# A change to a kernel

A Trainium2 kernel in raw Bass. Each change is traced through the code before it is run; then its result is given, and at the end why.

## The inputs

From the reference program:

~~~python
kernel_name = 'mk_xattn_ffn_d2_seqx_r4_d12f69'
~~~

The reference program's inputs, by name, type and shape:

~~~text
x: float32 [8, 256, 512]
ctx_2048: float32 [8, 256, 512]
L0_xattn_time_decay: float32 [512]
L0_xattn_time_first: float32 [512]
L0_ffn_sw1: float32 [256, 512]
L0_ffn_swg: float32 [256, 512]
L0_ffn_sw2: float32 [512, 256]
L0_ffn_rw1: float32 [16, 256, 128]
L0_ffn_rwg: float32 [16, 256, 128]
L0_ffn_rw2: float32 [16, 128, 256]
L0_ffn_Wg: float32 [16, 512]
L0_ffn_Wdown: float32 [128, 512]
L0_ffn_Wup: float32 [512, 128]
L0_ffn_biases: float32 [16]
L1_xattn_Wh: float32 [4, 128, 128]
L1_xattn_wg_w: float32 [512, 512]
L1_xattn_wo_w: float32 [512, 512]
L1_xattn_gn_gamma: float32 [512]
L1_xattn_gn_beta: float32 [512]
L1_ffn_Wsh_up: float32 [2, 512, 256]
L1_ffn_Wsh_down: float32 [2, 256, 512]
L1_ffn_Wrt_up: float32 [16, 512, 256]
L1_ffn_Wrt_down: float32 [16, 256, 512]
L1_ffn_W_router: float32 [512, 16]
~~~

## The kernel

This version passes the check below. Parts that the changes do not touch are left out, as marked.

~~~python
from contextlib import ExitStack
import concourse.bass as bass
from concourse import mybir
F32 = mybir.dt.float32
F32R = mybir.dt.float32r
BF16 = mybir.dt.bfloat16
I32 = mybir.dt.int32
U32 = mybir.dt.uint32
ALU = mybir.AluOpType
ACT = mybir.ActivationFunctionType
AX_X = mybir.AxisListType.X
P = 128
B, S, D = 8, 256, 512
T = B * S
NT = T // P
GT = 4
GW = GT * P
NG = NT // GT
KD = D // P
# ... lines 20 to 25 left out
LN_EPS = 1e-5
NEVER = -1e38
class Ticks:
    def __init__(self, sem, base=0):
        self.sem, self.base, self.n = sem, base, 0
    def tick(self, ins):
        ins.then_inc(self.sem, 1)
        self.n += 1
        return self.base + self.n
# ... lines 35 to 40 left out
class Memory:
    def __init__(self, nc, ctx):
        self.nc, self.ctx, self.sems = nc, ctx, []
    def sb(self, name, shape, dtype=F32):
        return self.ctx.enter_context(self.nc.sbuf_tensor(name, shape, dtype))
    def pair(self, name, shape):
        return self.sb(name + "_hi", shape, F32R), self.sb(name + "_lo", shape, F32R)
    def bank(self, name, dtype=F32):
        return self.ctx.enter_context(self.nc.psum_tensor(name, [P, 512], dtype))
    def sem(self, name):
        self.sems.append(self.ctx.enter_context(self.nc.semaphore(name)))
        return self.sems[-1]
def wait_count(eng, sem, count):
    if not isinstance(count, int) or count > 0:
        eng.wait_ge(sem, count)
def wait_alone(eng, sem, count, passed):
    if not isinstance(count, int) or count > 0:
        eng.wait_ge(sem, count)
        if not isinstance(count, int):
            eng.sem_inc(passed, 1)
# ... lines 61 to 74 left out
def mix_stage(nc, kept, io):
# ... lines 76 to 82 left out
    with ExitStack() as ctx:
        mem = Memory(nc, ctx)
        sb, sem = mem.sb, mem.sem
        front = mem.pair("w_front", [P, KD, C_ALL])
        raw = sb("w_raw", [P, 2, C_ROUTE + E0])
        shared_down = mem.pair("w_shared_down", [P, HJ, D])
# ... lines 89 to 98 left out
        xn = sb("xn", [P, GT, D])
# ... lines 100 to 115 left out
        cut = sb("cut", [P, NT, E0])
        top8 = sb("top8", [P, NT, TOP0])
        prob_sum = sb("prob_sum", [P, NT])
        gate_t = xn[0:E0]
# ... lines 120 to 132 left out
        stats_ready, meanvar_ready, rstd_ready, vareps_ready, normed, turned = (
            [sem(f"{name}_{which}") for which in range(2)]
            for name in ("stats_ready", "meanvar_ready", "rstd_ready", "vareps_ready", "normed", "turned"))
# ... lines 136 to 146 left out
        block = ctx.enter_context(nc.Block())
        def act_read(g, fill):
            return g * len(ACT_READS) + ACT_READS.index(fill) + 1
        def dve_read(g, fill):
            return g * len(DVE_READS) + DVE_READS.index(fill) + 1
        weight_parts = [(front[0][:, k, 0:C_ROUTE + E0], front[1][:, k, 0:C_ROUTE + E0], C_ROUTE + E0) for k in range(KD)]
        weight_parts += [(shared_down[0][:, j, :], shared_down[1][:, j, :], D) for j in range(HJ)]
# ... lines 154 to 161 left out
        def _(sp):
            x_in = io["x"].rearrange("(n p) d -> p n d", p=P)
            ctx_in = io["ctx_t"].rearrange("(c p) t -> p c t", p=P)
            for g in range(NG):
                sp.dma_start(kept.x[:, g * GT:(g + 1) * GT, :], x_in[:, g * GT:(g + 1) * GT, :]
                             ).then_inc(x_loaded, 16)
                if g == 0:
                    sp.wait_ge(x_loaded, 16)
                    for slot in range(2):
                        sp.dma_start(ctx_t[:, slot], ctx_in[:, :, slot * GW:(slot + 1) * GW]
                                     ).then_inc(ctx_loaded, 16)
                        sp.wait_ge(ctx_loaded, 16 * slot + 16)
                sp.wait_ge(x_loaded, 16 * g + 16)
            with sp.Fori(2, NG) as g:
                sp.wait_ge(v_ready, g * KD - KD)
                sp.dma_start(ctx_t[:, g % 2], ctx_in[:, :, bass.ds(g * GW, GW)]).then_inc(ctx_loaded, 16)
                wait_alone(sp, ctx_loaded, g * 16 + 16, kept.passed)
            sp.wait_ge(gate_t_ready, NG)
            sp.dma_start(kept.gate_dram.rearrange("e (g t) -> e g t", g=NG), gate_t).then_inc(gate_stored, 16)
            sp.wait_ge(gate_stored, 16)
        @block.gpsimd
        def _(pool):
            pool.memset(kept.ones[:, :], 1.0).then_inc(set_pool, 1)
            pool.memset(minus_half[:, :], -0.5).then_inc(set_pool, 1)
            pool.wait_ge(set_pool, 1)
            pool.affine_select(out=kept.ident[:, :], in_=kept.ones[:, :], pattern=[[-1, P]],
                               compare_op=ALU.is_equal, fill=0.0, base=0,
                               channel_multiplier=1).then_inc(set_pool, 1)
            pool.wait_ge(set_pool, 3)
            def rstds(g, norm):
                wait_alone(pool, meanvar_ready[norm], g * GT + GT, kept.passed)
                pool.tensor_scalar(vareps[:, norm], meanvar[:, norm, :, 1], LN_EPS, None, ALU.add
                                   ).then_inc(vareps_ready[norm], 1)
                pool.wait_ge(vareps_ready[norm], g + 1)
                wait_count(pool, normed[norm], g * GT)
                pool.tensor_tensor(rstd[:, norm], vareps[:, norm], minus_half[:, :], ALU.pow).then_inc(rstd_ready[norm], 1)
# ... lines 198 to 259 left out
        def _(act):
# ... lines 261 to 267 left out
            def keys(g):
                for i in range(GT):
                    act.wait_ge(turned[0], g * GT + i + 1)
# ... lines 271 to 282 left out
            def second_norm(g):
                for i in range(GT):
                    act.wait_ge(turned[1], g * GT + i + 1)
# ... lines 286 to 290 left out
            def turned_logit_and_latent(g):
# ... lines 292 to 295 left out
                act.activation(kept.latent[:, bass.ds(g * GW, GW)], out_bank[2][:, :], ACT.Copy).then_inc(read_act, 1)
# ... lines 297 to 334 left out
        def _(dve):
# ... lines 336 to 343 left out
            def statistics(g, which):
                if which == 0:
                    wait_alone(dve, x_loaded, g * 16 + 16, kept.passed)
                else:
                    wait_alone(dve, y_added, g * KD + KD, kept.passed)
                for i in range(GT):
                    dve.bn_stats(stats[:, which, i, :], kept.x[:, g * GT + i, :]).then_inc(stats_ready[which], 1)
                for i in range(GT):
                    wait_alone(dve, stats_ready[which], g * GT + i + 1, kept.passed)
                    dve.bn_aggr(meanvar[:, which, i, :], stats[:, which, i, :]).then_inc(meanvar_ready[which], 1)
            def normed_row(g, which, i):
                dve.wait_ge(rstd_ready[which], g + 1)
                if which == 0:
                    wait_count(dve, turned[1], (g - 2) * GT + i + 1)
                    wait_count(dve, turned[0], (g - 1) * GT + i + 1)
                elif is_last(g):
                    dve.wait_ge(turned[1], (g - 1) * GT + i + 1)
                else:
                    dve.wait_ge(turned[0], (g + 1) * GT + i + 1)
                dve.tensor_scalar(xn[:, i, :], kept.x[:, g * GT + i, :], meanvar[:, which, i, 0:1],
                                  rstd[:, which, i:i + 1], ALU.subtract, ALU.mult).then_inc(normed[which], 1)
# ... lines 365 to 367 left out
            def keys_are_there(g):
                mixed.base, mixed.n = g * DVE_MIX, 0
# ... lines 370 to 456 left out
            def hidden(g, j):
                routed.base, routed.n = g * DVE_MOE, j
# ... lines 459 to 473 left out
            def group(mix, moe):
                mix(statistics, 0)
                moe(statistics, 1)
                for i in range(GT):
                    mix(normed_row, 0, i)
                for i in range(GT):
                    moe(normed_row, 1, i)
# ... lines 481 to 508 left out
        def _(pe):
            pe.wait_ge(set_pool, 3)
            def turn(g, which):
                for i in range(GT):
# ... lines 513 to 524 left out
                    for c in range(KD):
                        done = pe.transpose(turn_bank[i % 2][:, c * P:(c + 1) * P], xn[:, i, c * P:(c + 1) * P],
                                            kept.ident[:, :])
                    done.then_inc(turned[which], 1)
            def turn_y(g, c):
                pe.wait_ge(y_ready, g * KD + c + 1)
                wait_count(pe, y_added, g * KD + c - 1)
                for i in range(GT):
                    done = pe.transpose(y_bank[c % 2][:, i * P:(i + 1) * P], num[:, c % 2, i * P:(i + 1) * P],
                                        kept.ident[:, :])
# ... lines 535 to 541 left out
            def logits_and_latent(g):
# ... lines 543 to 547 left out
                wait_alone(pe, read_dve, g * len(DVE_READS) - 1, kept.passed)
                for i in range(GT):
                    done = pe.transpose(out_bank[1][:, i * E0:(i + 1) * E0], logit_t[:, i * P:(i + 1) * P],
                                        kept.ident[0:E0, 0:E0])
# ... lines 552 to 580 left out
            def turn_gates(g):
                if is_last(g):
                    pe.wait_ge(y_added, NG * KD)
                    pe.wait_ge(lo_ready, NG * GT)
                    for n in range(NG):
                        pe.wait_ge(gate_ready, 1 if n < NG - 1 else 2)
                        for i in range(GT):
                            done = pe.transpose(gate_bank[n][0:E0, i * P:(i + 1) * P], cut[:, n * GT + i, :],
                                                kept.ident[:, :])
# ... lines 590 to 605 left out
    for sem in sems:
        pool.sem_clear(sem)
def latent_moe_stage(nc, kept, io):
# ... lines 609 to 612 left out
    with ExitStack() as ctx:
        mem = Memory(nc, ctx)
        sb, sem = mem.sb, mem.sem
# ... lines 616 to 637 left out
        block = ctx.enter_context(nc.Block())
# ... lines 639 to 644 left out
        def _(sp):
            load(sp, 0, 0)
            load(sp, 0, 1)
            with sp.Fori(1, E0 // 2) as pair:
                e = 2 * pair
                for i in range(2):
                    wait_alone(sp, w_lo, e + i - 1, kept.passed)
                    wait_alone(sp, hid_ready, (e + i - 1) * HALVES, kept.passed)
                    load(sp, e, i)
        @block.gpsimd
        def _(pool):
            pool.memset(zeros[:, :], 0.0).then_inc(zeros_set, 1)
            clear(pool, kept.finished)
            def pair_of_experts(e):
                for m in range(2 * HALVES):
                    n = e * HALVES + m
                    i, g = m // HALVES, m % HALVES // HJ
                    if m % HALVES == 0:
                        pool.wait_ge(gates_loaded[i], e * 8 + 16)
                    pool.wait_ge(prod_ready, n + 1)
                    wait_count(pool, hid_lo, n - 3)
                    pool.tensor_tensor(hid[:, m % 4], prod[:, m % 2], gates[:, i, g * GW:(g + 1) * GW],
                                       ALU.mult).then_inc(hid_ready, 1)
            pair_of_experts(0)
            with pool.Fori(1, E0 // 2) as pair:
                e = 2 * pair
                pair_of_experts(e)
        @block.scalar
        def _(act):
            for g in range(NG):
                part = slice(g * GW, (g + 1) * GW)
                act.activation(latp[0][:, part], kept.latent[:, part], ACT.Copy).then_inc(lat_hi, 1)
# ... lines 677 to 698 left out
            for g in range(NG):
                act.activation(kept.latent[:, g * GW:(g + 1) * GW], acc[g][:, :], ACT.Copy).then_inc(acc_read, 1)
        @block.vector
        def _(dve):
            for g in range(NG):
                part = slice(g * GW, (g + 1) * GW)
                dve.wait_ge(lat_hi, g + 1)
                dve.tensor_tensor(latp[1][:, part], kept.latent[:, part], whole(latp[0][:, part]),
# ... lines 707 to 777 left out
class Split:
# ... lines 779 to 784 left out
        _, hi, _, width = self.parts[n]
# ... lines 786 to 788 left out
        for n, (src, hi, _, width) in enumerate(self.parts):
# ... lines 790 to 798 left out
    def on_pool(self, pool, parts):
        for n in parts:
            _, hi, lo, _ = self.parts[n]
            pool.wait_ge(self.hi_ready, n + 1)
            pool.tensor_tensor(lo, self.raw_part(n), whole(hi), ALU.subtract).then_inc(self.lo_ready, 1)
class Norm:
    def __init__(self, mem, name, eps, passed):
        self.eps, self.passed = eps, passed
# ... lines 807 to 812 left out
        self.half_set, self.vareps_ready = mem.sem(name + "_half_set"), mem.sem(name + "_vareps_ready")
        self.rstd_ready, self.normed = mem.sem(name + "_rstd_ready"), mem.sem(name + "_normed")
    def pool_start(self, pool):
        pool.memset(self.minus_half[:, :], -0.5).then_inc(self.half_set, 1)
        pool.wait_ge(self.half_set, 1)
    def on_pool(self, pool, n):
        wait_alone(pool, self.meanvar_ready, n * GT + GT, self.passed)
        pool.tensor_scalar(self.vareps[:, :], self.meanvar[:, :, 1], self.eps, None, ALU.add).then_inc(self.vareps_ready, 1)
        pool.wait_ge(self.vareps_ready, n + 1)
        wait_count(pool, self.normed, n * GT)
# ... lines 823 to 832 stand in the diff
                          ALU.subtract, ALU.mult).then_inc(self.normed, 1)
def query_stage(nc, kept, io):
    FILLS = 2 * KD
    with ExitStack() as ctx:
        mem = Memory(nc, ctx)
        sb, sem = mem.sb, mem.sem
        w_up, w_head, w_gate = mem.pair("w_up0", [P, D]), mem.pair("w_head", [P, D]), mem.pair("w_ogate", [P, KD, D])
        split = Split(mem, "query_w",
                      [(io["wup_t"], w_up[0][:, :], w_up[1][:, :], D),
                       (io["heads"].rearrange("h p e -> p h e"), w_head[0][:, :], w_head[1][:, :], D)]
                      + [(io["wg"][k * P:(k + 1) * P, :], w_gate[0][:, k], w_gate[1][:, k], D) for k in range(KD)])
        norm = Norm(mem, "query_norm", LN_EPS, kept.passed)
        accp = mem.pair("accp", [P, GW])
        xn = sb("xn2", [P, GT, D])
# ... lines 847 to 852 left out
        turned, hi_ready, lo_ready = sem("turned2"), sem("xn2t_hi"), sem("xn2t_lo")
        filled, read = sem("filled2"), sem("read2")
        block = ctx.enter_context(nc.Block())
# ... lines 856 to 858 left out
        def _(pool):
            norm.pool_start(pool)
            clear(pool, kept.finished)
            split.on_pool(pool, range(1))
            norm.on_pool(pool, 0)
            split.on_pool(pool, range(1, len(split.parts)))
            norm.on_pool(pool, 1)
            with pool.Fori(2, NG) as g:
                norm.on_pool(pool, g)
        @block.sync
        def _(sp):
            split.load(sp)
            sp.dma_start(kept.head_raw[:, :].rearrange("p (h e) -> p h e", h=KD), io["heads"].rearrange("h p e -> p h e")
                         ).then_inc(kept.head_loaded, 16)
            sp.dma_start(kept.ctx_raw[:, :], io["ctx_t"][0:P, :]).then_inc(kept.ctx_loaded, 16)
        @block.scalar
        def _(act):
            def sums(g):
                wait_count(act, row_filled, g * GT)
                act.activation(accp[0][:, :], kept.latent[:, bass.ds(g * GW, GW)], ACT.Copy).then_inc(acc_hi, 1)
            def turned_rows(g):
                for i in range(GT):
                    act.wait_ge(turned, g * GT + i + 1)
                    act.activation(xnt[0][:, g % 2, :, i * P:(i + 1) * P], by_chunk(turn_bank[i % 2][:, :]),
                                   ACT.Copy).then_inc(hi_ready, 1)
            def outputs(g, fills):
                part = bass.ds(g * GW, GW)
                for m in fills:
                    act.wait_ge(filled, g * FILLS + m + 1)
                    out = kept.queries[:, m, part] if m < KD else kept.ogate[:, m - KD, part]
                    act.activation(out, out_bank[m % 4][:, :], ACT.Copy if m < KD else ACT.Relu).then_inc(read, 1)
            split.on_scalar(act, range(1))
            sums(0)
            split.on_scalar(act, range(1, len(split.parts)))
# ... lines 893 to 902 left out
        def _(dve):
            def rows(g):
                dve.wait_ge(acc_hi, g + 1)
                dve.tensor_tensor(accp[1][:, :], kept.latent[:, bass.ds(g * GW, GW)], whole(accp[0][:, :]),
                                  ALU.subtract).then_inc(acc_lo, 1)
                for i in range(GT):
# ... lines 909 to 911 left out
                    if i > 0:
                        wait_alone(dve, row_added, g * GT + i, kept.passed)
                        norm.stats_on_vector(dve, g, i - 1, kept.x[:, g * GT + i - 1, :])
                wait_alone(dve, row_added, g * GT + GT, kept.passed)
                norm.stats_on_vector(dve, g, GT - 1, kept.x[:, g * GT + GT - 1, :])
                norm.meanvar_on_vector(dve, g)
                for i in range(GT):
                    wait_count(dve, turned, (g - 1) * GT + i + 1)
                    norm.rows_on_vector(dve, i, kept.x[:, g * GT + i, :], xn[:, i, :])
# ... lines 921 to 929 left out
        def _(pe):
            pe.wait_ge(split.lo_ready, 1)
# ... lines 932 to 937 left out
            def turns(g):
                for i in range(GT):
                    pe.wait_ge(norm.normed, g * GT + i + 1)
                    wait_count(pe, lo_ready, g * GT + i - 1)
                    for c in range(KD):
                        done = pe.transpose(turn_bank[i % 2][:, c * P:(c + 1) * P], xn[:, i, c * P:(c + 1) * P],
                                            kept.ident[:, :])
                    done.then_inc(turned, 1)
            def outputs(g, fills):
                pe.wait_ge(lo_ready, g * GT + GT)
                pe.wait_ge(split.lo_ready, len(split.parts))
# ... lines 949 to 970 left out
def attention_stage(nc, kept, io):
    H2 = S // 2
    MASKED = S + H2
    with ExitStack() as ctx:
        mem = Memory(nc, ctx)
        sb, sem = mem.sb, mem.sem
        mask = sb("mask", [P, KD, MASKED])
        w_raw, ctx_raw = kept.head_raw, kept.ctx_raw
        w_all = mem.pair("head_w_all", [P, D])
# ... lines 980 to 1000 left out
        block = ctx.enter_context(nc.Block())
# ... lines 1002 to 1004 left out
        def _(sp):
            sp.dma_start(mask[:, :, :], io["mask"]).then_inc(mask_loaded, 16)
            with sp.Fori(1, KD) as h:
                sp.wait_ge(ctx_lo, h * NG)
                sp.dma_start(ctx_raw[:, :], io["ctx_t"][bass.ds(h * P, P), :]).then_inc(ctx_loaded, 16)
        @block.gpsimd
        def _(pool):
            pool.memset(attp[0][:, 1, 0:H2].bitcast(F32), 1.0)
            pool.memset(attp[1][:, 1, 0:H2].bitcast(F32), 0.0).then_inc(ones_set, 1)
            pool.wait_ge(w_hi, 1)
            pool.tensor_tensor(w_all[1][:, :], w_raw[:, :], whole(w_all[0][:, :]), ALU.subtract).then_inc(w_lo, 1)
            pool.wait_ge(w_lo, 1)
            def place_weights(h):
                wait_count(pool, key_filled, h * NG)
                for n in range(2):
                    pool.tensor_copy(w_head[n][:, :], whole(w_all[n][:, bass.ds(h * P, P)])).then_inc(w_slot, 1)
            place_weights(0)
            with pool.Fori(1, KD) as h:
                place_weights(h)
        @block.scalar
        def _(act):
# ... lines 1026 to 1042 left out
            def queries(h):
                wait_count(act, scored, h * 2)
                for g in range(NG):
                    act.activation(queryp[0][:, part(g)], kept.queries[:, h, part(g)], ACT.Copy).then_inc(query_hi, 1)
# ... lines 1047 to 1054 left out
            def outputs(h):
                act.wait_ge(query_lo, h * NG + NG)
                for n in range(4):
                    s, half = n // 2, n % 2
                    act.wait_ge(o_filled, h * 4 + n + 1)
                    act.activation(kept.queries[:, h, :].rearrange("p (b s d) -> p b s d", s=2, d=P)[:, 4 * half:4 * half + 4, s, :],
                                   o_bank[n % 2][:, :].rearrange("p (b d) -> p b d", b=4), ACT.Copy).then_inc(o_read, 1)
            def head(h, more):
                values(h)
                if more:
                    ctx_parts(h + 1)
                    read_keys(h + 1)
                    queries(h + 1)
                outputs(h)
            ctx_parts(0)
            queries(0)
# ... lines 1071 to 1076 left out
        def _(dve):
# ... lines 1078 to 1091 left out
            def queries(h):
                for g in range(NG):
                    dve.wait_ge(query_hi, h * NG + g + 1)
                    dve.tensor_tensor(queryp[1][:, part(g)], kept.queries[:, h, part(g)], whole(queryp[0][:, part(g)]),
# ... lines 1096 to 1118 left out
            def head(h, more):
# ... lines 1120 to 1124 left out
                if more:
                    split_keys(h + 1)
                    queries(h + 1)
            dve.wait_ge(mask_loaded, 16)
            ctx_parts(0)
            queries(0)
# ... lines 1131 to 1136 left out
        def _(pe):
# ... lines 1138 to 1145 left out
            def head(h, more):
                for g in range(NG):
                    pe.wait_ge(keys_read, h * NG + g + 1)
                    wait_count(pe, value_lo, h * NG + g - 1)
                    for i in range(GT):
                        col = g * GW + i * P
                        done = pe.transpose(value_bank[g % 2][:, i * P:(i + 1) * P], keys[:, col:col + P], kept.ident[:, :])
# ... lines 1153 to 1178 left out
def output_stage(nc, kept, io):
    GN_EPS = 1e-3
    with ExitStack() as ctx:
        mem = Memory(nc, ctx)
        sb, sem = mem.sb, mem.sem
        w_out = mem.pair("w_out", [P, KD, D])
        split = Split(mem, "out_w", [(io["wo"][k * P:(k + 1) * P, :], w_out[0][:, k], w_out[1][:, k], D) for k in range(KD)])
        norm = Norm(mem, "out_norm", GN_EPS, kept.passed)
        gamma_beta = sb("gamma_beta", [P, 2, KD])
        yn = sb("yn", [P, GT, D])
# ... lines 1189 to 1194 left out
        turned, y_read, z_ready, z_hi, z_lo = sem("turned4"), sem("y_read"), sem("z_ready"), sem("z_hi"), sem("z_lo")
        row_filled, row_added = sem("row4_filled"), sem("row4_added")
        block = ctx.enter_context(nc.Block())
        def out_row(g, i):
            return kept.queries[:, :, bass.ds(g * GW + i * P, P)]
        @block.gpsimd
        def _(pool):
            norm.pool_start(pool)
            norm.on_pool(pool, 0)
            split.on_pool(pool, range(len(split.parts)))
            norm.on_pool(pool, 1)
            with pool.Fori(2, NG) as g:
                norm.on_pool(pool, g)
        @block.sync
        def _(sp):
            split.load(sp)
        @block.scalar
        def _(act):
            act.dma_start(gamma_beta[:, :, :], io["gamma_beta"]).then_inc(small_loaded, 16)
            split.on_scalar(act, range(len(split.parts)))
            act.wait_ge(small_loaded, 16)
            def gated(g, slot):
                for c in range(KD):
                    n = g * KD + c
                    act.wait_ge(turned, n + 1)
                    wait_count(act, z_ready, n - 1)
                    act.activation(yt[:, c % 2], turn_bank[c][:, :], ACT.Identity, scale=gamma_beta[:, 0, c:c + 1],
                                   bias=gamma_beta[:, 1, c:c + 1]).then_inc(y_read, 1)
                    act.wait_ge(z_ready, n + 1)
                    if c == 0:
                        wait_count(act, row_filled, g * GT - GT)
                    act.activation(zp[slot][0][:, c], z[:, c % 2], ACT.Copy).then_inc(z_hi, 1)
            for g in range(NG):
                gated(g, g % 2)
        @block.vector
        def _(dve):
            def norms(g):
                for i in range(GT):
                    norm.stats_on_vector(dve, g, i, out_row(g, i))
                norm.meanvar_on_vector(dve, g)
                wait_count(dve, turned, g * KD)
                for i in range(GT):
                    norm.rows_on_vector(dve, i, out_row(g, i), yn[:, i, :].rearrange("p (h d) -> p h d", h=KD))
# ... lines 1238 to 1250 left out
            def step(g, slot):
                norms(g + 1)
                gated(g, slot)
                rows(g - 1)
            norms(0)
            norms(1)
# ... lines 1257 to 1263 left out
        def _(pe):
            def turns(g):
                pe.wait_ge(norm.normed, g * GT + GT)
                for c in range(KD):
                    wait_count(pe, y_read, (g - 1) * KD + c + 1)
                    for i in range(GT):
                        done = pe.transpose(turn_bank[c][:, i * P:(i + 1) * P], yn[:, i, c * P:(c + 1) * P], kept.ident[:, :])
                    done.then_inc(turned, 1)
            def rows(g):
                pe.wait_ge(split.lo_ready, KD)
                pe.wait_ge(z_lo, g * KD + KD)
                for i in range(GT):
                    wait_count(pe, row_added, g * GT - GT + i + 1)
                    for k in range(KD):
                        done = product(pe, row_bank[i][:, :], [x[:, k, i * P:(i + 1) * P] for x in zp[g % 2]],
                                       [w[:, k] for w in w_out], first=(k == 0), last=(k == KD - 1))
                    done.then_inc(row_filled, 1)
            turns(0)
            for g in range(NG):
                if g + 1 < NG:
                    turns(g + 1)
                rows(g)
def router_stage(nc, kept, io):
    NH = 2 * HID // P
    with ExitStack() as ctx:
        mem = Memory(nc, ctx)
        sb, sem = mem.sb, mem.sem
        w_route, w_up, w_down = mem.pair("w_route", [P, KD, P]), mem.pair("w_shup", [P, KD, D]), mem.pair("w_shdown", [P, NH, D])
        split = Split(mem, "shared_w",
                      [(io["w_router"].rearrange("(k p) e -> p k e", p=P), w_route[0][:, :, 0:E1], w_route[1][:, :, 0:E1], KD * E1)]
                      + [(io["wsh_up"][k * P:(k + 1) * P, :], w_up[0][:, k], w_up[1][:, k], D) for k in range(KD)]
                      + [(io["wsh_down"][j * P:(j + 1) * P, :], w_down[0][:, j], w_down[1][:, j], D) for j in range(NH)])
        norm = Norm(mem, "route_norm", LN_EPS, kept.passed)
        xn = sb("xn3", [P, GT, D])
# ... lines 1298 to 1313 left out
        base = sb("base", [P, NT, E1])
# ... lines 1315 to 1318 left out
        lane_hot = split.raw[:, 0:4, :].rearrange("p n m -> p (n m)").bitcast(BF16).rearrange("p (c j l) -> p c j l", c=2, j=NT)
# ... lines 1320 to 1326 left out
        row_stored = [sem(f"row5_stored{i}") for i in range(GT)]
        turned, hi_ready, lo_ready = sem("turned5"), sem("xn3t_hi"), sem("xn3t_lo")
# ... lines 1329 to 1334 left out
        block = ctx.enter_context(nc.Block())
# ... lines 1336 to 1348 left out
        def _(sp):
            rows = kept.xn_dram.rearrange("(n p) d -> p n d", p=P)
            with sp.Fori(0, NG) as g:
                for i in range(GT):
                    sp.wait_ge(norm.normed, g * GT + i + 1)
                    sp.dma_start(rows[:, bass.ds(g * GT + i, 1), :].rearrange("p n d -> p (n d)"), xn[:, i, :]
                                 ).then_inc(row_stored[i], 16)
            for i in range(GT):
                sp.wait_ge(row_stored[i], 16 * NG)
        @block.gpsimd
        def _(pool):
            norm.pool_start(pool)
            for tile, pattern, base_value, per_partition in (
                    (expert_no[:, :], [[1, E1]], 0, 0), (slot_no[:, :], [[1, SLOTS]], 0, 0),
                    (lane_no[:, :], [[1, P]], 0, 0), (tile_ends[:, :], [[P, NT + 1]], 0, 0),
                    (tile_no[:, :], [[1, NT]], 0, 0), (row_no[:, :], [[1, 1]], 0, 1)):
                pool.iota(tile, pattern, base=base_value, channel_multiplier=per_partition,
                          allow_small_or_imprecise_dtypes=True)
            pool.memset(keep[:, :, :], 1.0)
            pool.memset(all_ones[:, :], 1.0).then_inc(set_pool, 1)
            pool.wait_ge(set_pool, 1)
            pool.memset(keep[:, :, 0:1], 0.0)
            pool.affine_select(out=before_me[:, :], in_=kept.ones[:, :], pattern=[[1, P]], compare_op=ALU.is_gt,
                               fill=0.0, base=0, channel_multiplier=-1).then_inc(set_pool, 1)
            norm.on_pool(pool, 0)
            split.on_pool(pool, range(1))
            norm.on_pool(pool, 1)
            split.on_pool(pool, range(1, 1 + KD))
            norm.on_pool(pool, 2)
            split.on_pool(pool, range(1 + KD, len(split.parts)))
            norm.on_pool(pool, 3)
        @block.scalar
        def _(act):
            split.load(act)
            def ahead(g):
                for i in range(GT):
                    act.wait_ge(turned, g * GT + i + 1)
                    act.activation(xnt[0][:, :, bass.ds(g * GW + i * P, P)], by_chunk(turn_bank[i % 2][:, :]),
                                   ACT.Copy).then_inc(hi_ready, 1)
            def logits_part(g):
                act.wait_ge(logit_filled, g + 1)
# ... lines 1390 to 1402 left out
                        wait_count(act, row_filled, g * GT)
                    act.activation(hidp[0][:, j], hid[:, j % 2], ACT.Copy).then_inc(hid_hi, 1)
            def ahead_and_weights(g):
                ahead(g)
                if g == 0:
                    split.on_scalar(act, range(len(split.parts)))
            staggered(ahead_and_weights, logits_part, shared_part)
            act.wait_ge(shifted, 1)
            act.activation(flat(probs[:, :, :]), flat(logits[:, :, :]), ACT.Exp).then_inc(exped, 1)
            shared_part(NG - 2)
# ... lines 1413 to 1434 stand in the diff
                    dve.tensor_tensor(hidp[1][:, j], hid[:, j % 2], whole(hidp[0][:, j]), ALU.subtract).then_inc(hid_lo, 1)
            def add_rows(g, tiles):
                for i in tiles:
                    row = kept.x[:, g * GT + i, :]
                    dve.wait_ge(row_filled, g * GT + i + 1)
                    dve.tensor_tensor(row, row, row_bank[i % 2][:, :], ALU.add).then_inc(row_added, 1)
            def shared_part(g):
                split_hidden(g, range(NH))
                add_rows(g, range(GT))
            step = Ticks(plan)
# ... lines 1445 to 1450 left out
            def choose():
# ... lines 1452 to 1467 left out
                for c in range(2):
                    last = step.tick(dve.tensor_tensor(picked[:, c], along(expert_no[:, :], NT, 1),
                                                       along(choice[:, c], E1, 2), ALU.is_equal))
                dve.wait_ge(plan, last)
                dve.tensor_tensor(member[:, :, :], picked[:, 0], picked[:, 1], ALU.add).then_inc(member_ready, 1)
            def plan_slots():
# ... lines 1474 to 1479 left out
                on(dve.tensor_tensor(base[:, :, :], counts[:, :, :].rearrange("p e j -> p j e"), total, ALU.subtract))
                on(dve.tensor_tensor(base[:, :, :], base[:, :, :], before, ALU.add))
# ... lines 1482 to 1489 left out
            def place(c):
                part = wide[:, 16 * c:16 * c + NT, :]
                on(dve.tensor_tensor(part, picked[:, c], base[:, :, :], ALU.mult))
                on(dve.tensor_reduce(rank[:, c], part, AX_X, ALU.add))
                on(dve.tensor_tensor(part, picked[:, c], along(slot_start[:, :], NT, 1), ALU.mult))
                on(dve.tensor_reduce(first[:, c], part, AX_X, ALU.add))
                on(dve.tensor_tensor(part, along(rank[:, c], NT, 2), along(tile_ends[:, 1:NT + 1], NT, 1), ALU.is_ge))
                on(dve.tensor_reduce(skip[:, c], part, AX_X, ALU.add))
                on(dve.tensor_tensor(first[:, c], first[:, c], skip[:, c], ALU.add))
                on(dve.scalar_tensor_tensor(lane[:, c], skip[:, c], float(-P), rank[:, c], ALU.mult, ALU.add))
                on(dve.scalar_tensor_tensor(kept.route_row[:, c], first[:, c], float(P), lane[:, c], ALU.mult, ALU.add))
            def number_slots(c):
                step.tick(dve.tensor_tensor(lane_hot[:, c], along(lane_no[:, :], NT, 1), along(lane[:, c], P, 2),
                                            ALU.is_equal))
                slot_hot = slot_ids[:, c, :, 1, :]
# ... lines 1505 to 1511 stand in the diff
            choose()
            split_hidden(NG - 2, range(NH))
            plan_slots()
            add_rows(NG - 2, (0, 1))
            place(0)
            add_rows(NG - 2, (2, 3))
            place(1)
            split_hidden(NG - 1, (0, 1))
            dve.wait_ge(split.lo_ready, len(split.parts))
# ... lines 1521 to 1529 left out
        def _(pe):
            def ahead(g):
                for i in range(GT):
                    pe.wait_ge(norm.normed, g * GT + i + 1)
                    wait_count(pe, lo_ready, g * GT + i - 1)
                    for c in range(KD):
                        done = pe.transpose(turn_bank[i % 2][:, c * P:(c + 1) * P], xn[:, i, c * P:(c + 1) * P],
                                            kept.ident[:, :])
                    done.then_inc(turned, 1)
            def logits_part(g):
                pe.wait_ge(lo_ready, g * GT + GT)
                pe.wait_ge(split.lo_ready, 1)
# ... lines 1542 to 1549 left out
                for i in range(GT):
                    done = pe.transpose(plan_bank[:, i * E1:(i + 1) * E1], logit_t[:, i * P:(i + 1) * P],
                                        kept.ident[0:E1, 0:E1])
                done.then_inc(logit_turned, 1)
            def up_part(g):
                pe.wait_ge(split.lo_ready, len(split.parts))
# ... lines 1556 to 1589 left out
def routed_stage(nc, kept, io):
    CU, CD = KD * HID, HJ * D
    AHEAD = 2
    SETS = 4
    with ExitStack() as ctx:
        mem = Memory(nc, ctx)
        sb, sem = mem.sb, mem.sem
        w_up, w_down = sb("w_rt_up", [P, E1, CU]), sb("w_rt_down", [P, E1, CD])
        rows = sb("slot_rows", [P, 2, D])
# ... lines 1599 to 1602 left out
        y = sb("slot_y", [P, 2, D])
# ... lines 1604 to 1609 left out
        turned, xt_ready = sem("rows_turned"), sem("xt_ready")
# ... lines 1611 to 1613 left out
        picks = sb("picks", [P, SETS, 2, D])
# ... lines 1615 to 1617 left out
        block = ctx.enter_context(nc.Block())
# ... lines 1619 to 1633 left out
        def _(sp):
            def load(e):
                sp.dma_start(w_up[:, e], io["wrt_up"][e]).then_inc(w_loaded[e], 16)
                sp.dma_start(w_down[:, e], io["wrt_down"][e]).then_inc(w_loaded[e], 16)
            for e in range(AHEAD):
                load(e)
            for e in range(E1):
                sp.wait_ge(w_loaded[e], 32)
                sp.sem_inc(w_ready, 1)
                if e + AHEAD < E1:
                    load(e + AHEAD)
            out = io["out"].rearrange("(n p) d -> p n d", p=P)
            def store(j, i, r):
                sp.wait_ge(added, j + 1)
                sp.dma_start(out[:, bass.ds(j, 1), :], kept.x[:, bass.ds(j, 1), :]).then_inc(out_stored, 16)
            tiles(sp, store)
            sp.wait_ge(out_stored, 16 * NT)
        @block.gpsimd
        def _(pool):
            def fetch(s, i):
                wait_count(pool, fetched[i], (s - i) * 8)
                pool.tensor_copy(index[i][:, :], kept.slot_token[:, bass.ds(s, 1)]).then_inc(indexed, 1)
                pool.wait_ge(indexed, s + 1)
                wait_alone(pool, turned, s - 1, kept.passed)
                pool.indirect_dma_start(rows[:, i, :], None, kept.xn_dram, bass.IndirectOffsetOnAxis(index[i][:, :], 0)
                                        ).then_inc(fetched[i], 16)
            def fetch_back(j, i, r):
                wait_count(pool, added, j - SETS + 1)
                for c in range(2):
                    pool.tensor_copy(pick_index[i][c][:, :], kept.route_row[:, c, bass.ds(j, 1)]).then_inc(pick_indexed, 1)
                wait_alone(pool, pick_indexed, 2 * j + 2, kept.passed)
                for c in range(2):
                    pool.indirect_dma_start(picks[:, i, c, :], None, kept.y_dram, bass.IndirectOffsetOnAxis(pick_index[i][c][:, :], 0)
                                            ).then_inc(picks_fetched[i], 16)
            slots(pool, fetch)
            pool.wait_ge(y_stored[0], 16 * ((SLOTS + 1) // 2))
            pool.wait_ge(y_stored[1], 16 * (SLOTS // 2))
            tiles(pool, fetch_back)
# ... lines 1672 to 1696 left out
        def _(dve):
            def turned_rows(s, i):
                dve.wait_ge(turned, s + 1)
# ... lines 1700 to 1731 left out
        def _(pe):
            def turn(s, i):
                pe.wait_ge(fetched[i], (s - i) * 8 + 16)
                wait_count(pe, xt_ready, s - 1)
                for c in range(KD):
                    done = pe.transpose(turn_bank[i][:, c * P:(c + 1) * P], rows[:, i, c * P:(c + 1) * P], kept.ident[:, :])
                done.then_inc(turned, 1)
            def turn_mid(s, i):
                pe.wait_ge(mid_ready, s + 1)
                wait_count(pe, mid_t_ready, s - 1)
                for j in range(HJ):
                    done = pe.transpose(mid_bank[i][:, j * P:(j + 1) * P], mid[i][:, j * P:(j + 1) * P], kept.ident[:, :])
# ... lines 1744 to 1751 left out
            def down(s, i, e):
                pe.wait_ge(mid_t_ready, s + 1)
                wait_count(pe, y_ready, s - 1)
                for j in range(HJ):
                    done = pe.matmul(y_bank[i][:, :], mid_t[i][:, j], w_down[:, bass.ds(e, 1), j * D:(j + 1) * D]
# ... lines 1757 to 1772 left out
            step(1, 1)
            step(2, 0)
            step(3, 1)
            with pe.Fori(2, SLOTS // 2) as pair:
                s = 2 * pair
                step(s, 0)
                step(s + 1, 1)
            step(SLOTS - 1, 0, turn_next=False)
            turn_mid(SLOTS - 1, 0)
# ... lines 1782 to 1788 stand in the diff
        kept.gate_dram = nc.dram_tensor("gate_scratch", [E0, T], F32).ap()
        kept.passed = mem.sem("passed")
        kept.x = mem.sb("x_rows", [P, NT, D])
        kept.ident = mem.sb("ident", [P, P])
        kept.ones = mem.sb("ones", [P, P])
        with ExitStack() as latent_ctx:
# ... lines 1795 to 1800 stand in the diff
                kept.ogate = att.sb("ogate", [P, KD, T])
# ... lines 1802 to 1811 stand in the diff
    kept.slot_expert = mem.sb("slot_expert", [P, SLOTS], I32)
# ... lines 1813 to 1819 stand in the diff
    expo = np.arange(S, dtype=np.float64)[None, :] - np.arange(S, dtype=np.float64)[:, None]
    table = np.where(expo[None] <= 0, gam[:, None, None] ** np.minimum(expo, 0.0)[None], 0.0)
    table = table / np.sqrt(table.sum(axis=-1))[:, None, :] / np.sqrt(float(P))
    turned = table.transpose(2, 0, 1)
    return np.ascontiguousarray(np.concatenate([turned[0:P], turned[P:S, :, P:S]], axis=2).astype(np.float32))
def layouts(a):
    import numpy as np
    def rows(x):
        return np.ascontiguousarray(x)
    return {
        "x": rows(a["x"].reshape(T, D)),
        "ctx_t": rows(a["ctx_2048"].reshape(T, D).T),
# ... lines 1832 to 1845 left out
        "wsh_up": rows(a["L1_ffn_Wsh_up"].transpose(1, 0, 2).reshape(D, 2 * HID)),
        "wsh_down": rows(a["L1_ffn_Wsh_down"].reshape(2 * HID, D)),
        "wrt_up": rows(a["L1_ffn_Wrt_up"].reshape(E1, KD, P, HID).transpose(0, 2, 1, 3).reshape(E1, P, KD * HID)),
        "wrt_down": rows(a["L1_ffn_Wrt_down"].reshape(E1, HJ, P, D).transpose(0, 2, 1, 3).reshape(E1, P, HJ * D)),
# ... lines 1850 to 1853 left out
def kernel(**inputs):
# ... lines 1855 to 1857 left out
    arrays, io = {}, {}
    for name, a in layouts(inputs).items():
        arrays["in_" + name] = a
        io[name] = nc.dram_tensor("in_" + name, a.shape, mybir.dt.from_np(a.dtype), kind="ExternalInput").ap()
    io["out"] = nc.dram_tensor("out_rows", [T, D], F32, kind="ExternalOutput").ap()
    build(nc, io)
    result = run_bass_kernel_spmd(nc, [arrays], core_ids=[0])
    return result.results[0]["out_rows"].reshape(B, S, D)
~~~

## The check

Each version is built for the chip and then run in the instruction-level simulator with its race detector on. The run must end, and the outputs must be finite and agree with the reference within bounds. A version can fail by a data race, a semaphore race, a deadlock, NaN or inf, wrong values, a read of memory that it has not written, or a refusal by the build. The simulator fills memory that was never written with NaN and refuses most reads of bytes that still belong to an earlier tile.

## Change 1, to the kernel above

~~~diff
--- before.py
+++ after.py
@@ -823,10 +823,12 @@
         pool.tensor_tensor(self.rstd[:, :], self.vareps[:, :], self.minus_half[:, :], ALU.pow).then_inc(self.rstd_ready, 1)
     def stats_on_vector(self, dve, n, i, row):
         dve.bn_stats(self.stats[:, i, :], row).then_inc(self.stats_ready, 1)
-    def meanvar_on_vector(self, dve, n):
+    def meanvar_of(self, dve, n):
         for i in range(GT):
             wait_alone(dve, self.stats_ready, n * GT + i + 1, self.passed)
             dve.bn_aggr(self.meanvar[:, i, :], self.stats[:, i, :]).then_inc(self.meanvar_ready, 1)
+    def meanvar_on_vector(self, dve, n):
+        self.meanvar_of(dve, n)
         dve.wait_ge(self.rstd_ready, n + 1)
     def rows_on_vector(self, dve, i, row, out):
         dve.tensor_scalar(out, row, self.meanvar[:, i, 0:1], self.rstd[:, i:i + 1],
@@ -1413,22 +1415,25 @@
             shared_part(NG - 1)
         @block.vector
         def _(dve):
-            def norms(g):
+            def statistics(g):
                 for i in range(GT):
                     norm.stats_on_vector(dve, g, i, kept.x[:, g * GT + i, :])
-                norm.meanvar_on_vector(dve, g)
-                for i in range(GT):
-                    wait_count(dve, turned, g * GT + i - GT + 1)
-                    wait_count(dve, row_stored[i], 16 * g)
-                    norm.rows_on_vector(dve, i, kept.x[:, g * GT + i, :], xn[:, i, :])
+                norm.meanvar_of(dve, g)
+            def normed_row(g, i):
+                dve.wait_ge(norm.rstd_ready, g + 1)
+                wait_count(dve, turned, g * GT + i - GT + 1)
+                wait_count(dve, row_stored[i], 16 * g)
+                norm.rows_on_vector(dve, i, kept.x[:, g * GT + i, :], xn[:, i, :])
             def ahead(g):
                 for i in range(GT):
                     part = bass.ds(g * GW + i * P, P)
                     dve.wait_ge(hi_ready, g * GT + i + 1)
                     dve.tensor_tensor(xnt[1][:, :, part], by_chunk(turn_bank[i % 2][:, :]), whole(xnt[0][:, :, part]),
                                       ALU.subtract).then_inc(lo_ready, 1)
-                if g + 1 < NG:
-                    norms(g + 1)
+                    if g + 1 < NG:
+                        normed_row(g + 1, i)
+                if g + 2 < NG:
+                    statistics(g + 2)
             def split_hidden(g, chunks):
                 for j in chunks:
                     dve.wait_ge(hid_hi, g * NH + j + 1)
@@ -1505,7 +1510,10 @@
                 on(dve.tensor_tensor(slot_hot, along(slot_no[:, :], NT, 1), along(first[:, c], SLOTS, 2), ALU.is_equal))
                 on(dve.tensor_scalar(slot_ids[:, c, :, 0, :], slot_hot, row_no[:, 0:1], None, ALU.mult))
                 dve.tensor_tensor(slot_hot, slot_hot, along(tile_no[:, :], SLOTS, 2), ALU.mult).then_inc(ids_hot, 1)
-            norms(0)
+            statistics(0)
+            for i in range(GT):
+                normed_row(0, i)
+            statistics(1)
             for part in w_route:
                 dve.memset(part[:, :, E1:P].bitcast(F32), 0.0).then_inc(set_dve, 1)
             staggered(ahead, lambda g: None, shared_part)
@@ -1782,7 +1790,7 @@
             down(SLOTS - 1, 0, expert(SLOTS - 1))
 class Kept:
     pass
-def build(nc, io):
+def build(nc, io, upto=9):
     kept = Kept()
     with ExitStack() as ctx:
         mem = Memory(nc, ctx)
@@ -1795,6 +1803,8 @@
             kept.latent = Memory(nc, latent_ctx).sb("latent", [P, T])
             kept.finished = mix_stage(nc, kept, io)
             kept.finished = latent_moe_stage(nc, kept, io)
+            if upto == 2:
+                return dump(nc, kept, io, kept.latent[:, :])
             with ExitStack() as att_ctx:
                 att = Memory(nc, att_ctx)
                 kept.queries = att.sb("queries", [P, KD, T])
@@ -1802,10 +1812,16 @@
                 kept.head_raw, kept.ctx_raw = att.sb("head_raw", [P, D]), att.sb("ctx_raw", [P, T])
                 kept.head_loaded, kept.ctx_loaded = att.sem("head_loaded"), att.sem("first_ctx_loaded")
                 query_stage(nc, kept, io)
+                if upto == 3:
+                    return dump(nc, kept, io, kept.queries[:, 0, :])
                 attention_stage(nc, kept, io)
+                if upto == 4:
+                    return dump(nc, kept, io, kept.queries[:, 0, :])
                 output_stage(nc, kept, io)
-        moe_stages(nc, kept, io, mem)
-def moe_stages(nc, kept, io, mem):
+        if upto == 5:
+            return dump(nc, kept, io, kept.x[:, 0:4, :].rearrange("p n d -> p (n d)"))
+        moe_stages(nc, kept, io, mem, upto)
+def moe_stages(nc, kept, io, mem, upto=9):
     kept.xn_dram = nc.dram_tensor("xn_scratch", [T, D], F32).ap()
     kept.y_dram = nc.dram_tensor("y_scratch", [SLOTS * P, D], F32).ap()
     kept.slot_token = mem.sb("slot_token", [P, SLOTS], I32)
@@ -1813,7 +1829,41 @@
     kept.route_row = mem.sb("route_row", [P, 2, NT], I32)
     kept.route_gate = mem.sb("route_gate", [P, 2, NT])
     router_stage(nc, kept, io)
+    if upto == 6:
+        return dump(nc, kept, io, kept.x[:, 0:4, :].rearrange("p n d -> p (n d)"))
     routed_stage(nc, kept, io)
+def tail(nc, io, upto):
+    kept = Kept()
+    with ExitStack() as ctx:
+        mem = Memory(nc, ctx)
+        kept.passed = mem.sem("passed")
+        kept.x = mem.sb("x_rows", [P, NT, D])
+        kept.ident = mem.sb("ident", [P, P])
+        kept.ones = mem.sb("ones", [P, P])
+        l, m = mem.sem("l"), mem.sem("m")
+        with nc.Block() as block:
+            @block.sync
+            def _(sp):
+                sp.dma_start(kept.x[:, :, :], io["x3"].rearrange("(n p) d -> p n d", p=P)).then_inc(l, 16)
+                sp.wait_ge(l, 16)
+            @block.gpsimd
+            def _(pool):
+                pool.memset(kept.ones[:, :], 1.0).then_inc(m, 1)
+                pool.wait_ge(m, 1)
+                pool.affine_select(out=kept.ident[:, :], in_=kept.ones[:, :], pattern=[[-1, P]],
+                               compare_op=ALU.is_equal, fill=0.0, base=0,
+                               channel_multiplier=1).then_inc(m, 1)
+                pool.wait_ge(m, 2)
+        moe_stages(nc, kept, io, mem, upto)
+def dump(nc, kept, io, what):
+    with ExitStack() as ctx:
+        done = ctx.enter_context(nc.semaphore("dumped"))
+        block = ctx.enter_context(nc.Block())
+        @block.sync
+        def _(sp):
+            sp.dma_start(io["out"].rearrange("(n p) d -> p n d", p=P), kept.x[:, :, :]).then_inc(done, 16)
+            sp.dma_start(io["dbg"], what).then_inc(done, 16)
+            sp.wait_ge(done, 32)
 def decay_mask():
     import numpy as np
     gam = 1.0 - 2.0 ** (-5.0 - np.arange(KD, dtype=np.float64))
~~~

### Trace

1. The diff in order.
 - Norm: `meanvar_of` is split out of `meanvar_on_vector`, which keeps the `rstd_ready` wait. It touches stats, meanvar, `stats_ready` and `meanvar_ready`.
 - Router vector block: `norms` becomes `statistics(g)` and `normed_row(g, i)`. In `ahead(g)`, `normed_row(g + 1, i)` now stands inside the loop over i, and `statistics(g + 2)` follows the loop. It touches meanvar, rstd, xn, `turned`, `row_stored`, `lo_ready` and `normed`.
 - Router vector start: `statistics(0)`, four rows of group 0, then `statistics(1)`.
 - `build`, `moe_stages`: `upto=9` and early returns. `tail` and `dump` are new functions.

2. The helper split. Query and output stages still call `meanvar_on_vector(dve, n)`, which runs the four bn_aggr and then `dve.wait_ge(self.rstd_ready, n + 1)`. Their instruction streams are identical to before.

3. The debugging branches. The printed call is `build(nc, io)`, so `upto` is 9. None of 2, 3, 4, 5, 6 matches, and `tail` is not called. `moe_stages(..., 9)` emits the same router and routed stages, and no scratch or semaphore is added.

4. Can `statistics(1)` overwrite meanvar while Pool still reads group 0? `normed_row(0, 0)` waits for `rstd_ready` 1. Pool raises that with the pow that follows its vareps instruction and the wait on `vareps_ready` 1, so the meanvar read is complete. Vector's own reads of meanvar stand earlier on its queue, and each next bn_aggr waits for `stats_ready` of a bn_stats issued after them, as in the old order. For g = 2, `statistics(2)` follows `normed_row(1, 3)`, after `rstd_ready` 2; for g = 3, it follows `rstd_ready` 3. Every trip has this shape, and no overwrite appears.

5. Can rstd be overwritten too early, now that statistics run ahead? `wait_count(pool, self.normed, n * GT)` holds the pow of n = 1 until `normed` 4, n = 2 until 8 and n = 3 until 12. All four rows of the preceding group are then finished. The vareps write for n comes only after meanvar of n, which Vector starts after `rstd_ready` n. Closed.

6. xn slots. `normed_row(1, 0)` waits for `turned` 1 and `row_stored[0]` 16; `normed_row(2, 3)` waits for `turned` 8 and `row_stored[3]` 32; `normed_row(3, 3)` waits for `turned` 12 and `row_stored[3]` 48. Each is the last transpose and the last store of that slot. Operands and memories are those of the old row instruction.

7. kept.x. Rows of g + 1 and statistics of g + 2 are read in `ahead(g)`. `add_rows` changes rows of group g, which needs products of group g already normalised. The reads of later groups precede their additions on the same Vector queue, and each addition waits for `row_filled`, raised by products of rows already normalised.

8. Progress of the new interleaving in the first trip. Vector now runs in `ahead(0)`: wait `hi_ready` 1, lo part 0 (`lo_ready` = 1), then `normed_row(1, 0)`, which begins with `dve.wait_ge(norm.rstd_ready, g + 1)` at g = 1, so `rstd_ready` must be 2. Who raises 2? Only Pool's `norm.on_pool(pool, 1)`.

9. Pool's order is untouched:
 `norm.on_pool(pool, 0)`
 `split.on_pool(pool, range(1))`
 `norm.on_pool(pool, 1)`
 `split.on_pool` for part 0 begins with `pool.wait_ge(self.hi_ready, n + 1)`, so split `hi_ready` must be 1 first. This is the split's semaphore, not the router's `xn3t_hi`.

10. What raises the split's `hi_ready`? The scalar block runs `split.load(act)`, then `ahead_and_weights`, which is `ahead(g)` followed at g = 0 by `split.on_scalar(act, range(len(split.parts)))`. The body of `on_scalar` is left out, but it is the method that produces the rounded hi copy which `on_pool` subtracts. `load` is the DMA of the raw parts, called on Sync in other stages. So part 0 becomes hi only after ScalarE leaves `ahead(0)`.

11. ScalarE's `ahead(0)` waits `act.wait_ge(turned, g * GT + i + 1)` for 1, 2, 3 and 4. TensorE's `ahead(0)` makes those values, with `wait_count(pe, lo_ready, g * GT + i - 1)`:
 - i = 0: count -1, no wait; `turned` becomes 1.
 - i = 1: count 0, no wait; `turned` becomes 2.
 - i = 2: `lo_ready` 1, met by Vector's lo part 0; `turned` becomes 3.
 - i = 3: `lo_ready` 2, needed before `turned` can become 4.
 `lo_ready` 2 comes from Vector's lo part for i = 1, which in the new order stands behind `normed_row(1, 0)`.

12. Does the ring close? Vector waits for `rstd_ready` 2; Pool waits for split `hi_ready` 1; ScalarE waits for `turned` 4; TensorE waits for `lo_ready` 2; Vector is the only writer of `lo_ready`, and it is the engine waiting for `rstd_ready` 2. ScalarE and Vector queues are strict FIFO by the Trainium skill's PSUM page, so the later lo instruction cannot pass the blocked row. Pool's sequencer runs its waits in program order as well.

13. Could an omitted line break the ring? `staggered` is left out, but its first argument at g = 0 has to come before any logits or shared part of group 0, since those need `lo_ready` 4 on TensorE. On ScalarE the weight split stands textually after `ahead(g)` inside the same function. In the old order, all four lo parts ran before `norms(1)`. TensorE then reached `turned` 4, ScalarE went on to the weights and Pool to `on_pool(1)`. Issuing `statistics(1)` early supplies `meanvar_ready` 8, but Pool is not stopped at that wait.

14. Later trips (g = 1, 2) would have the weights split already, and their Pool waits could be met. The block is confined to g = 0, yet it lies on every schedule because no timing enters it. Before it, the streams of the earlier stages are unchanged, and the router accesses up to that point are ordered by steps 4 to 7. The forecast is a four-engine circular wait in the router stage at the first `normed_row(1, 0)`, so the run does not end.

Verdict before the run: it deadlocks (chance of passing: 3 in 100).

### Result

The version deadlocked.

~~~text
DeadlockException: Deadlock detected!
simulate(): machine quiescent with 27 timeline(s) still parked — deadlock:
  core 0 I-6080: parked on SemWait { wait: SyncWait { sync_type: semaphore, id: 237, ant_name: Some("shared_w_hi_ready"), wait_mode: sem_ge_imm, wait_value: Some(1), wait_reg: None }, receive_overhead_ns: 35 }
  core 0 I-6130: parked on SemWait { wait: SyncWait { sync_type: semaphore, id: 251, ant_name: Some("turned5"), wait_mode: sem_ge_imm, wait_value: Some(4), wait_reg: None }, receive_overhead_ns: 8 }
[cut]
~~~

## Trying a fix

Steps 8 to 12 found it: the message, cut after two lines, shows `shared_w_hi_ready` parked at 1 (Pool, step 9) and `turned5` at 4 (ScalarE, step 11). Pool must run `norm.on_pool(pool, 1)` before part 0; the interleaved rows then stay.

~~~diff
--- before.py
+++ after.py
@@ -1374,6 +1374,6 @@
                                fill=0.0, base=0, channel_multiplier=-1).then_inc(set_pool, 1)
             norm.on_pool(pool, 0)
+            norm.on_pool(pool, 1)
             split.on_pool(pool, range(1))
-            norm.on_pool(pool, 1)
             split.on_pool(pool, range(1, 1 + KD))
             norm.on_pool(pool, 2)
~~~

Pool's norm 1 now needs only `meanvar_ready` 8 and `normed` 4, both raised before Vector enters `ahead(0)`, so `rstd_ready` 2 arrives without ScalarE. Norms 2 and 3 still follow weight parts, but ScalarE splits those right after `ahead(0)`, likely waiting only for loads; their statistics and rows come one trip earlier. The remaining risk is a left-out wait in `on_scalar` or `staggered`, or a race that the deadlock hid; both look small. Chance of passing: 90 in 100.

The patched version passed the check.

The pass confirms that moving norm 1 ahead of part 0 breaks the ring; the patched version was not run on a chip. It cures the fault and keeps the interleaved rows. Part 0's low copy now comes after norm 1 on Pool. The forecast's "needs only" leaves out `vareps_ready` 2, which Pool itself raises. Its "one trip earlier" holds for the statistics alone: `statistics(2)` moved from `ahead(1)` to `ahead(0)`, but the rows of group 2 still stand in `ahead(1)`, now inside its loop. What `on_scalar` and `staggered` wait for was a guess at left-out lines, marked likely for the first.

## Why change 1 failed

Each engine meets its waits in program order, by the code; the PSUM page's strict FIFO for ScalarE and VectorE agrees, and the Trainium skill's page on hangs lists an unsatisfiable set of waits as a cause. The passing kernel had the same Pool order, but there Vector issued all four lo parts before `norms(1)`. A chip would hang too (not run).

The trace in hindsight. The forecast was right, and by the real cause; steps 8 to 12 decided it, and they hold. Step 10 rested on the left-out body of `on_scalar`, and step 13 on the left-out `staggered`. The message shows two waits that are never met; it names no engine, and the code places them on Pool and ScalarE. The part printed here shows no Vector or TensorE wait, so those two links rest on the code. The pass of the patched version, which changes only Pool's order, agrees with the ring.

To carry over. When a wait is moved from after a loop to inside it, follow that wait through every engine's program order and check that none of its producers, direct or indirect, needs something that the waiting engine issues only after the wait, such as a later trip of the same loop. Here the producer chain passed through Pool's weight split and ScalarE's `ahead(0)`.
